# Reordering the opening of the expert (MoE) phase on the tensor and vector engines: router logits, first two experts, gate transposes and the b2 term

A Trainium2 kernel in raw Bass, reviewed for correctness before it was run.

## The reference

~~~python
import numpy as np
import jax
import jax.numpy as jnp
def _softmax(x, axis=-1):
    return jax.nn.softmax(x, axis=axis)
def _gelu(x):
    return jax.nn.gelu(x, approximate=True)
def _silu(x):
    return jax.nn.silu(x)
def _sigmoid(x):
    return jax.nn.sigmoid(x)
def _layernorm(x, axis=-1, eps=1e-05):
    m = jnp.mean(x, axis=axis, keepdims=True)
    v = jnp.var(x, axis=axis, keepdims=True)
    return (x - m) / jnp.sqrt(v + eps)
def _scatter_add(tgt, idx, src, axis=0):
    return tgt.at[idx].add(src)
def _segment_sum(src, seg, n):
    return jax.ops.segment_sum(src, seg, n)
kernel_name = 'mk_perceiver_d1_seqx_r8_a9fd08'
def setup_inputs(seed: int=0):
    np.random.seed(seed)
    _w = jnp.asarray
    def _rec_inputs():
        import jax
        import jax.numpy as jnp
        _rk = jax.random.key(seed)
        x = -0.0002928 + 1 * jax.random.normal(jax.random.fold_in(_rk, 1), (16, 64, 128), jnp.float32)
        _lenS = 64 - jax.random.randint(jax.random.fold_in(_rk, 7), (16,), 0, max(1, 64 // 4) + 1, jnp.int32)
        _lenS2 = 1601 - jax.random.randint(jax.random.fold_in(_rk, 8), (16,), 0, max(1, 1601 // 4) + 1, jnp.int32)
        _ctx_1024P = jax.random.normal(jax.random.fold_in(_rk, 11), (16, 16, 128), jnp.float32)
        _ctx_1024c = jax.random.dirichlet(jax.random.fold_in(_rk, 511), 0.3 * jnp.ones((16,), jnp.float32), (16, 1601))
        _ctx_1024t = jnp.einsum('bsk,bkd->bsd', _ctx_1024c, _ctx_1024P)
        _ctx_1024t = _ctx_1024t * jax.lax.rsqrt(jnp.mean(jnp.square(_ctx_1024t)) + 1e-12) * 0.953939
        ctx_1024 = -1.39393e-06 + 0.999914 * (_ctx_1024t + 0.3 * jax.random.normal(jax.random.fold_in(_rk, 611), (16, 1601, 128), jnp.float32))
        _validS = jnp.arange(64)[None, :] < _lenS[:, None]
        _validS2 = jnp.arange(1601)[None, :] < _lenS2[:, None]
        _causal = jnp.tril(jnp.ones((64, 64), dtype=bool))
        mask_BxSxS2_if1 = jnp.where(jnp.ones((16, 64, 1601), dtype=bool), 1, 0).astype(jnp.int32)
        return (x, ctx_1024, mask_BxSxS2_if1)
    x, ctx_1024, mask_BxSxS2_if1 = _rec_inputs()
    def _L0_xattn_setup():
        import jax, jax.numpy as jnp
        import numpy as np
        N_HEAD = 16
        N_FEAT = 128
        D_K = N_FEAT // N_HEAD
        key = jax.random.key(seed)
        ks = jax.random.split(key, 11)
        B, T1, T2 = (2, 256, 256)
        s = 0.02
        return {'query': jax.random.normal(ks[0], (B, T1, N_FEAT), jnp.float32), 'key_': jax.random.normal(ks[1], (B, T2, N_FEAT), jnp.float32), 'value': jax.random.normal(ks[2], (B, T2, N_FEAT), jnp.float32), 'mask': jnp.ones((B, T1, T2), jnp.int32), 'Wq': jax.random.normal(ks[3], (N_FEAT, N_FEAT), jnp.float32) * s, 'bq': jnp.zeros((N_FEAT,), jnp.float32), 'Wk': jax.random.normal(ks[4], (N_FEAT, N_FEAT), jnp.float32) * s, 'bk': jnp.zeros((N_FEAT,), jnp.float32), 'Wv': jax.random.normal(ks[5], (N_FEAT, N_FEAT), jnp.float32) * s, 'bv': jnp.zeros((N_FEAT,), jnp.float32), 'Wo': jax.random.normal(ks[6], (N_FEAT, N_FEAT), jnp.float32) * s, 'bo': jnp.zeros((N_FEAT,), jnp.float32)}
    _L0_xattn_all = _L0_xattn_setup()
    _L0_xattn_in = {k: v for k, v in _L0_xattn_all.items() if k in ('Wq', 'bq', 'Wk', 'bk', 'Wv', 'bv', 'Wo', 'bo')}
    del _L0_xattn_all
    def _L0_attn_setup():
        import jax, jax.numpy as jnp
        import numpy as np
        N_HEADS = 16
        KV_HEADS = 4
        D_HEAD = 64
        D_MODEL = 128
        NUM_BUCKETS = 32
        MAX_DISTANCE = 128
        def _relative_position_bucket(relative_position, num_buckets=NUM_BUCKETS, max_distance=MAX_DISTANCE):
            nb = num_buckets // 2
            rel_buckets = (relative_position > 0).astype(jnp.int32) * nb
            rp = jnp.abs(relative_position)
            max_exact = nb // 2
            is_small = rp < max_exact
            rp_safe = jnp.maximum(rp, 1).astype(jnp.float32)
            rp_large = max_exact + (jnp.log(rp_safe / max_exact) / np.log(max_distance / max_exact) * (nb - max_exact)).astype(jnp.int32)
            rp_large = jnp.minimum(rp_large, nb - 1)
            return rel_buckets + jnp.where(is_small, rp, rp_large)
        def compute_bias(rel_bias, q_len, k_len):
            context_pos = jnp.arange(q_len)[:, None]
            memory_pos = jnp.arange(k_len)[None, :]
            buckets = _relative_position_bucket(memory_pos - context_pos)
            values = rel_bias[buckets]
            return jnp.transpose(values, (2, 0, 1))[None]
        key = jax.random.key(seed)
        ks = jax.random.split(key, 6)
        scale = D_MODEL ** (-0.5)
        return {'hidden_states': jax.random.normal(ks[0], (4, 256, D_MODEL), jnp.float32), 'Wq': jax.random.normal(ks[1], (N_HEADS * D_HEAD, D_MODEL), jnp.float32) * scale, 'Wk': jax.random.normal(ks[2], (N_HEADS * D_HEAD, D_MODEL), jnp.float32) * scale, 'Wv': jax.random.normal(ks[3], (N_HEADS * D_HEAD, D_MODEL), jnp.float32) * scale, 'Wo': jax.random.normal(ks[4], (D_MODEL, N_HEADS * D_HEAD), jnp.float32) * scale, 'rel_bias': jax.random.normal(ks[5], (NUM_BUCKETS, N_HEADS), jnp.float32)}
    _L0_attn_all = _L0_attn_setup()
    _L0_attn_in = {k: v for k, v in _L0_attn_all.items() if k in ('Wq', 'Wk', 'Wv', 'Wo', 'rel_bias')}
    del _L0_attn_all
    def _L0_ffn_setup():
        import jax, jax.numpy as jnp
        import numpy as np
        NEG_INF = -1e+30
        def _moe_forward(x, router_w, router_b, w1, b1, w2, b2, top_k=2):
            B, S, D = x.shape
            E = router_w.shape[1]
            logits = jnp.einsum('bsd,de->bse', x, router_w) + router_b
            top_vals, top_idx = jax.lax.top_k(logits, top_k)
            keep = jax.nn.one_hot(top_idx, E, dtype=logits.dtype).sum(-2) > 0
            sparse_logits = jnp.where(keep, logits, NEG_INF)
            gating = jax.nn.softmax(sparse_logits, axis=-1)
            xf = x.reshape(-1, D)
            gf = gating.reshape(-1, E)
            h = jax.nn.relu(jnp.einsum('td,edh->eth', xf, w1) + b1[:, None, :])
            y = jnp.einsum('eth,ehd->etd', h, w2) + b2[:, None, :]
            out = jnp.einsum('etd,te->td', y, gf)
            return out.reshape(B, S, D)
        key = jax.random.key(seed)
        ks = jax.random.split(key, 5)
        B, S, D, E, H = (2, 256, 128, 8, 512)
        scale = 0.02
        return {'x': jax.random.normal(ks[0], (B, S, D), dtype=jnp.float32), 'router_w': jax.random.normal(ks[1], (D, E), dtype=jnp.float32) * scale, 'router_b': jnp.zeros((E,), dtype=jnp.float32), 'w1': jax.random.normal(ks[2], (E, D, H), dtype=jnp.float32) * scale, 'b1': jnp.zeros((E, H), dtype=jnp.float32), 'w2': jax.random.normal(ks[3], (E, H, D), dtype=jnp.float32) * scale, 'b2': jnp.zeros((E, D), dtype=jnp.float32)}
    _L0_ffn_all = _L0_ffn_setup()
    _L0_ffn_in = {k: v for k, v in _L0_ffn_all.items() if k in ('router_w', 'router_b', 'w1', 'b1', 'w2', 'b2')}
    del _L0_ffn_all
    return {'x': x, 'ctx_1024': ctx_1024, 'mask_BxSxS2_if1': mask_BxSxS2_if1, 'L0_xattn_Wq': _L0_xattn_in['Wq'], 'L0_xattn_bq': _L0_xattn_in['bq'], 'L0_xattn_Wk': _L0_xattn_in['Wk'], 'L0_xattn_bk': _L0_xattn_in['bk'], 'L0_xattn_Wv': _L0_xattn_in['Wv'], 'L0_xattn_bv': _L0_xattn_in['bv'], 'L0_xattn_Wo': _L0_xattn_in['Wo'], 'L0_xattn_bo': _L0_xattn_in['bo'], 'L0_attn_Wq': _L0_attn_in['Wq'], 'L0_attn_Wk': _L0_attn_in['Wk'], 'L0_attn_Wv': _L0_attn_in['Wv'], 'L0_attn_Wo': _L0_attn_in['Wo'], 'L0_attn_rel_bias': _L0_attn_in['rel_bias'], 'L0_ffn_router_w': _L0_ffn_in['router_w'], 'L0_ffn_router_b': _L0_ffn_in['router_b'], 'L0_ffn_w1': _L0_ffn_in['w1'], 'L0_ffn_b1': _L0_ffn_in['b1'], 'L0_ffn_w2': _L0_ffn_in['w2'], 'L0_ffn_b2': _L0_ffn_in['b2']}
def reference(x, ctx_1024, mask_BxSxS2_if1, L0_xattn_Wq, L0_xattn_bq, L0_xattn_Wk, L0_xattn_bk, L0_xattn_Wv, L0_xattn_bv, L0_xattn_Wo, L0_xattn_bo, L0_attn_Wq, L0_attn_Wk, L0_attn_Wv, L0_attn_Wo, L0_attn_rel_bias, L0_ffn_router_w, L0_ffn_router_b, L0_ffn_w1, L0_ffn_b1, L0_ffn_w2, L0_ffn_b2):
    import jax
    import jax.numpy as jnp
    def _L0_xattn_ref(query, key_, value, mask, Wq, bq, Wk, bk, Wv, bv, Wo, bo):
        import jax, jax.numpy as jnp
        import numpy as np
        N_HEAD = 16
        N_FEAT = 128
        D_K = N_FEAT // N_HEAD
        B = query.shape[0]
        def heads(x, W, b):
            y = x @ W + b
            return y.reshape(B, -1, N_HEAD, D_K).transpose(0, 2, 1, 3)
        q = heads(query, Wq, bq)
        k = heads(key_, Wk, bk)
        v = heads(value, Wv, bv)
        scale = jnp.sqrt(jnp.asarray(D_K, jnp.float32))
        scores = jnp.einsum('bhqd,bhkd->bhqk', q, k) / scale
        m = mask[:, None, :, :]
        scores = jnp.where(m > 0, scores, jnp.asarray(-10000.0, scores.dtype))
        attn = jax.nn.softmax(scores, axis=-1)
        x = jnp.einsum('bhqk,bhkd->bhqd', attn, v)
        x = x.transpose(0, 2, 1, 3).reshape(B, -1, N_FEAT)
        return x @ Wo + bo
    def _L0_attn_ref(hidden_states, Wq, Wk, Wv, Wo, rel_bias):
        import jax, jax.numpy as jnp
        import numpy as np
        N_HEADS = 16
        KV_HEADS = 4
        D_HEAD = 64
        D_MODEL = 128
        NUM_BUCKETS = 32
        MAX_DISTANCE = 128
        def _relative_position_bucket(relative_position, num_buckets=NUM_BUCKETS, max_distance=MAX_DISTANCE):
            nb = num_buckets // 2
            rel_buckets = (relative_position > 0).astype(jnp.int32) * nb
            rp = jnp.abs(relative_position)
            max_exact = nb // 2
            is_small = rp < max_exact
            rp_safe = jnp.maximum(rp, 1).astype(jnp.float32)
            rp_large = max_exact + (jnp.log(rp_safe / max_exact) / np.log(max_distance / max_exact) * (nb - max_exact)).astype(jnp.int32)
            rp_large = jnp.minimum(rp_large, nb - 1)
            return rel_buckets + jnp.where(is_small, rp, rp_large)
        def compute_bias(rel_bias, q_len, k_len):
            context_pos = jnp.arange(q_len)[:, None]
            memory_pos = jnp.arange(k_len)[None, :]
            buckets = _relative_position_bucket(memory_pos - context_pos)
            values = rel_bias[buckets]
            return jnp.transpose(values, (2, 0, 1))[None]
        B, N, _ = hidden_states.shape
        G = N_HEADS // KV_HEADS
        q = (hidden_states @ Wq.T).reshape(B, N, N_HEADS, D_HEAD).transpose(0, 2, 1, 3)
        k = (hidden_states @ Wk.T).reshape(B, N, N_HEADS, D_HEAD).transpose(0, 2, 1, 3)
        v = (hidden_states @ Wv.T).reshape(B, N, N_HEADS, D_HEAD).transpose(0, 2, 1, 3)
        gq = q.reshape(B, G, KV_HEADS, N, D_HEAD)
        gk = k.reshape(B, G, KV_HEADS, N, D_HEAD).mean(axis=1)
        gv = v.reshape(B, G, KV_HEADS, N, D_HEAD).mean(axis=1)
        scores = jnp.einsum('bghnd,bhsd->bhns', gq, gk)
        bias = compute_bias(rel_bias, N, N)
        gbias = bias.reshape(1, G, KV_HEADS, N, N).mean(axis=1)
        scores = scores + gbias
        attn = jax.nn.softmax(scores.astype(jnp.float32), axis=-1).astype(scores.dtype)
        out = jnp.einsum('bhns,bhsd->bhnd', attn, gv)
        out = out.transpose(0, 2, 1, 3).reshape(B, N, KV_HEADS * D_HEAD)
        out = jnp.tile(out, (1, 1, G))
        return out @ Wo.T
    def _L0_ffn_ref(x, router_w, router_b, w1, b1, w2, b2):
        import jax, jax.numpy as jnp
        import numpy as np
        NEG_INF = -1e+30
        def _moe_forward(x, router_w, router_b, w1, b1, w2, b2, top_k=2):
            B, S, D = x.shape
            E = router_w.shape[1]
            logits = jnp.einsum('bsd,de->bse', x, router_w) + router_b
            top_vals, top_idx = jax.lax.top_k(logits, top_k)
            keep = jax.nn.one_hot(top_idx, E, dtype=logits.dtype).sum(-2) > 0
            sparse_logits = jnp.where(keep, logits, NEG_INF)
            gating = jax.nn.softmax(sparse_logits, axis=-1)
            xf = x.reshape(-1, D)
            gf = gating.reshape(-1, E)
            h = jax.nn.relu(jnp.einsum('td,edh->eth', xf, w1) + b1[:, None, :])
            y = jnp.einsum('eth,ehd->etd', h, w2) + b2[:, None, :]
            out = jnp.einsum('etd,te->td', y, gf)
            return out.reshape(B, S, D)
        return _moe_forward(x, router_w, router_b, w1, b1, w2, b2, top_k=2)
    x = x + _L0_xattn_ref(_layernorm(x, axis=-1), ctx_1024, ctx_1024, mask_BxSxS2_if1, L0_xattn_Wq, L0_xattn_bq, L0_xattn_Wk, L0_xattn_bk, L0_xattn_Wv, L0_xattn_bv, L0_xattn_Wo, L0_xattn_bo)
    x = x + _L0_attn_ref(_layernorm(x, axis=-1), L0_attn_Wq, L0_attn_Wk, L0_attn_Wv, L0_attn_Wo, L0_attn_rel_bias)
    x = x + _L0_ffn_ref(_layernorm(x, axis=-1), L0_ffn_router_w, L0_ffn_router_b, L0_ffn_w1, L0_ffn_b1, L0_ffn_w2, L0_ffn_b2)
    return x
_drawn_inputs = setup_inputs
def setup_inputs(seed=0):
    import zlib
    import numpy as np
    out = dict(_drawn_inputs(seed))
    spreads = {'L0_xattn_bq': (0.0, 0.8),
     'L0_xattn_bk': (0.0, 0.8),
     'L0_xattn_bv': (0.0, 0.1),
     'L0_xattn_bo': (0.0, 0.1),
     'L0_ffn_router_b': (0.0, 0.1),
     'L0_ffn_b1': (0.0, 0.581),
     'L0_ffn_b2': (0.0, 0.1)}
    factors = {'L0_xattn_Wq': 8.0, 'L0_xattn_Wk': 8.0}
    for name, (base, spread) in spreads.items():
        noise = np.random.default_rng([zlib.crc32(name.encode()), seed]).standard_normal(out[name].shape)
        drawn = base * np.exp(spread * noise) if base else spread * noise
        out[name] = jnp.asarray(drawn.astype(out[name].dtype))
    for name, factor in factors.items():
        out[name] = (out[name] * factor).astype(out[name].dtype)
    return out
~~~

## The kernel before

This version passed the check below.

Parts that the change does not touch are left out, as marked.

~~~python
from contextlib import ExitStack
import concourse.bass as bass
from concourse import mybir
F32 = mybir.dt.float32
F32R = mybir.dt.float32r
BF16 = mybir.dt.bfloat16
I32 = mybir.dt.int32
U32 = mybir.dt.uint32
ALU = mybir.AluOpType
ACT = mybir.ActivationFunctionType
AX = mybir.AxisListType
P = 128
B, SQ, D, SK = 16, 64, 128, 1601
NH, DK = 16, 8
NG = 4
KS = 96
NT = -(-SK // P)
TAIL = SK - (NT - 1) * P
SKP = SK + SK % 2
CH = 4
CW = [512, 512, 512, TAIL]
NJ = 8
UNITS = CH * NJ
TOK = B * SQ
NTT = TOK // P
EPS = 1e-5
MASKED = -10000.0
MARK = -125.0 * 2.0 ** 60
MARK_TO_MASKED = 80.0 * 2.0 ** -60
CHUNK_STEPS = {0: (1, 3, 0), 1: (1, 3, 1), 2: (1, 3, 2), 3: (2, 0, 0), 4: (2, 0, 1), 5: (2, 0, 2),
               6: (2, 1, 0), 7: (2, 1, 1), 8: (2, 1, 2), 10: (2, 2, 0), 11: (2, 2, 1), 12: (2, 2, 2)}
UNIT_SLOTS = [1, 2, 3, 3, 3, 3, 4, 4, 5, 4, 0, 0, 0]
UNIT_AT = [sum(UNIT_SLOTS[:t]) for t in range(NT)]
MAX_SLOT = 10
RELOC = 2 * 6 * 16
def tile_rows(t):
    return P if t < NT - 1 else TAIL
def cross_attention(nc, io, keep):
    ou, xall, cst, ones = keep.ou, keep.x, keep.constants, keep.ones
    ctxb, ctail, mraw = keep.context, keep.tail, keep.mask_raw
    with ExitStack() as ctx:
        def sb(name, shape, dt=F32):
            return ctx.enter_context(nc.sbuf_tensor(name, shape, dt))
        def sem(name):
            return ctx.enter_context(nc.semaphore(name))
# ... lines 46 to 66 left out
        ajunk = xn[:, :, :].rearrange("p t d -> p (t d)").bitcast(BF16)[:, 0:SK]
        xnT = sb("x_normed_T", [P, TOK])
        bst = sb("ln_stats", [P, NTT, 6])
        bag = sb("ln_mean_var", [P, NTT, 2])
# ... lines 71 to 82 left out
        s2 = [ctx.enter_context(nc.psum_tensor(f"scores{i}", [P, 1024], F32)) for i in range(2)]
        s1 = [ctx.enter_context(nc.psum_tensor(f"scores_rows{i}", [P, 512], F32)) for i in range(2)]
        po = ctx.enter_context(nc.psum_tensor("out_acc", [P, 512], F32))
        pc = ctx.enter_context(nc.psum_tensor("chunk", [P, 512], F32))
# ... lines 87 to 132 left out
        FIRST_BANKS = s1 + [s2[k // 2][:, 512 * (k % 2):512 * (k % 2) + 512] for k in range(4)]
        def one(ap, b):
            return ap[b] if isinstance(b, int) else ap[bass.ds(b, 1)].squeeze(0)
        @block.sync
        def _(sp):
            sp.dma_start(xall[:, :, :], io["x"].rearrange("b s d -> (b s) d").rearrange("(t p) d -> p t d", p=P)).then_inc(x_landed, 16)
            sp.dma_start(cst[:, :], io["constants"]).then_inc(const_landed, 16)
            def load_ctx(b, par):
                src = one(io["ctx"], b)
                if not (isinstance(b, int) and b < 2):
                    sp.wait_ge(tp_ready, CH * (b - 1))
                sp.dma_start(ctxb[:, par, :, :, :].rearrange("p c j d -> p c (j d)"),
                             src[0:3 * 512, :].rearrange("(c p j) d -> p c (j d)", p=P, j=4)).then_inc(ctx_landed[par], 16)
                sp.dma_start(ctail[:, par, :], src[3 * 512:SK, :]).then_inc(ctx_landed[par], 16)
            def load_mask(b):
                if not (isinstance(b, int) and b < 1):
                    sp.wait_ge(mark_ready, b)
                for r in range(2):
                    sp.dma_start(mraw[SQ * r:SQ * r + SQ, :], one(io["mask"], b)).then_inc(mask_landed, 16)
            def relocate(b, par, half, roles=(0, 1, 2)):
                sp.wait_ge(klo_ready, CH * b + 2 * (half + 1))
                lo, hi = (0, 1024) if half == 0 else (1024, SK)
                if half == 0 and not (isinstance(b, int) and b < 2):
                    sp.wait_ge(scores_ready, NT * (b - 2) + 8)
                for role in roles:
# ... lines 158 to 204 left out
        def _(pool):
# ... lines 206 to 214 left out
            def spread(dst, b, ready):
                out = dst[0:KS, :].rearrange("p (g h q) -> p g h q", g=NG, h=4)
                for h in range(4):
                    op = pool.tensor_tensor(out[:, :, h, :], qr[0:KS, :, b * SQ:(b + 1) * SQ] if isinstance(b, int)
                                            else qr[0:KS, :, bass.ds(b * SQ, SQ)],
                                            bd[:, h:h + 1].unsqueeze(1).to_broadcast([KS, NG, SQ]), ALU.mult)
                op.then_inc(ready, 1)
            def marks(b, par):
                if not (isinstance(b, int) and b < 2):
                    pool.wait_ge(unit_done, UNITS * (b - 1))
                pool.wait_ge(mask_landed, 32 * (b + 1))
# ... lines 226 to 258 left out
        def _(act):
# ... lines 260 to 264 left out
            def chunk_copy(b, par, c, step, pc=pc):
# ... lines 266 to 274 left out
                elif step == 1:
                    act.wait_ge(kproj_ready, q + 1)
                    if not (isinstance(b, int) and b < 1):
                        act.wait_ge(reloc_landed[c // 2], RELOC * b)
                    nc.scalar.activation(st_hi[:, 512 * c:512 * c + w], pc[:, 0:w], ACT.Identity, bias=bk[:, 0:1]).then_inc(khi_ready, 1)
                else:
                    act.wait_ge(vproj_ready, q + 1)
                    if not (isinstance(b, int) and b < 2):
                        act.wait_ge(pv_done, NT * (b - 2) + min(4 * c + 3, NT - 1) + 3)
                    n = 4 if c < 3 else 1
# ... lines 285 to 323 left out
            def batch(b, par, chunks, pass1):
                for t in range(NT):
                    ahead, c, step = CHUNK_STEPS.get(t - 1, (9, 0, 0))
                    if (ahead == 1 and pass1) or (ahead == 2 and chunks):
                        chunk_copy(b + ahead, (par + ahead) % 2, c, step)
                    exp(b, par, t)
                    if t == 3 and pass1:
                        mark_sum(b + 1, 1 - par)
                if chunks:
# ... lines 333 to 340 left out
        def _(pe):
# ... lines 342 to 346 left out
            def query(g):
# ... lines 348 to 350 left out
                for n in range(2):
                    last = nc.tensor.matmul(s2[(g + 1) % 2][0:KS, 512 * n:512 * n + 512], wqr[:, g, :, :].rearrange("p r c -> p (r c)"),
                                            xnT[:, 512 * n:512 * n + 512], start=True, stop=True)
                last.then_inc(qp_ready, 1)
            def chunk(b, par, c, step, pc=pc):
                q = CH * b + c
                w = CW[c]
                if step == 0:
                    if c == 0:
                        pe.wait_ge(ctx_landed[par], 16 * (b - par) + 32)
                    if not isinstance(b, int) or b > 0:
                        pe.wait_ge(v_copied, q)
                    elif c >= 2:
# ... lines 364 to 377 left out
            def unit(b, par, k, banks=s1):
# ... lines 379 to 382 left out
                if k in (0, 2 * NJ):
                    pe.wait_ge(reloc_landed[c // 2], RELOC * (b + 1))
                if not (isinstance(b, int) and u < len(banks)):
                    pe.wait_ge(unit_done, u + 1 - len(banks))
                w = CW[c] + CW[c] % 2
# ... lines 388 to 393 left out
            def score_rows(par, t, p0, p1, first):
                k = (NT * par + t) % 2
                r = tile_rows(t)
                for g in range(NG):
                    last = nc.tensor.matmul(s2[k][0:r, 256 * g:256 * g + 256], kst[par][p0:p1, g, P * t:P * t + r],
                                            q2[par][p0:p1, 256 * g:256 * g + 256], start=first and g % 2 == 0, stop=True,
                                            skip_group_check=True)
                return last
# ... lines 402 to 418 left out
            def pv(b, par, t, half):
# ... lines 420 to 426 left out
                for c in range(4):
                    j = 4 * half + c
                    last = nc.tensor.matmul(po[32 * c:32 * c + 32, P * half:P * half + P], vx[0:r, par, t, 32 * j:32 * j + 32],
                                            probs[0:r, k, P * j:P * j + P], start=(t == 0 and half == 0), stop=(t == NT - 1), skip_group_check=True)
                if half == 1:
                    last.then_inc(pv_done, 1)
# ... lines 433 to 459 left out
            def batch(b, par, chunks, pass1):
# ... lines 461 to 464 left out
                for t in range(NT):
# ... lines 466 to 474 left out
                    ahead, c, step = CHUNK_STEPS.get(t, (9, 0, 0))
                    here = t < NT - 1 and ((ahead == 1 and pass1) or (ahead == 2 and chunks))
                    if here:
                        chunk(b + ahead, (par + ahead) % 2, c, step)
                    for k in fill:
                        unit(b + 1, 1 - par, k)
                    if t == MAX_SLOT and pass1:
                        max_rows(b + 1, 1 - par)
                pv(b, par, NT - 1, 0)
# ... lines 484 to 493 left out
        def _(dve):
# ... lines 495 to 525 left out
            def query_lo(g):
                dve.wait_ge(qhi_ready, g + 1)
                nc.vector.scalar_tensor_tensor(out=qr[64:96, g, :], in0=s2[(g + 1) % 2][64:96, :], scalar=bqr[64:96, g:g + 1],
                                               in1=qr[64:96, g, :], op0=ALU.add, op1=ALU.subtract).then_inc(qr_ready, 1)
            def key_lo(b, c, pc=pc):
                q = CH * b + c
                w = CW[c]
                dve.wait_ge(khi_ready, q + 1)
                nc.vector.scalar_tensor_tensor(out=st_lo[:, 512 * c:512 * c + w], in0=pc[:, 0:w], scalar=bk[:, 0:1],
                                               in1=st_hi[:, 512 * c:512 * c + w].bitcast(F32), op0=ALU.add,
                                               op1=ALU.subtract).then_inc(klo_ready, 1)
            def unit(b, par, k, banks=s1):
# ... lines 538 to 541 left out
                dve.sem_inc(dve_passed, 1)
                if banks is not s1 and k >= 2:
                    dve.wait_ge(unit_done, k - 1)
                nc.vector.tensor_tensor_reduce(out=sjunk[:, k % 2, 0:CW[c]], in0=banks[k % len(banks)][:, 0:CW[c]], in1=a1[par][:, 512 * c:512 * c + CW[c]],
                                               scale=1.0, scalar=-3.0e38, op0=ALU.add, op1=ALU.max,
                                               accum_out=mx[:, par, j, c:c + 1]).then_inc(unit_done, 1)
            def find_max(b, par):
# ... lines 549 to 556 left out
                dve.wait_ge(max_chain, n + 2)
                then(nc.vector.tensor_scalar(flr[:, 1:2], flr[:, 0:1], MASKED, None, ALU.add), 3)
                then(nc.vector.tensor_scalar(negm[:, :], mxr[:, :], flr[:, 1:2], -1.0, ALU.max, ALU.mult), 4)
                then(nc.vector.tensor_copy(mh[:, 0:NJ].bitcast(F32R), negm[:, :]), 5)
# ... lines 561 to 567 left out
            dve.wait_ge(xnT_ready, 1)
            nc.vector.tensor_copy(xnT[:, :], s2[0][:, :]).then_inc(xnT_copied, 1)
            query_lo(0)
            query_lo(1)
# ... lines 572 to 582 left out
            def batch(pair, par, chunks, pass1):
                b = 2 * pair + par
                for t in range(NT):
                    fill = list(range(UNIT_AT[t], UNIT_AT[t] + UNIT_SLOTS[t])) if pass1 else []
                    ahead, c, step = CHUNK_STEPS.get(t - 1, (9, 0, 0))
                    if step == 1 and ((ahead == 1 and pass1) or (ahead == 2 and chunks)):
                        key_lo(b + ahead, c)
                    for k in fill:
                        unit(b + 1, 1 - par, k)
                    if t == MAX_SLOT - 1 and pass1:
                        find_max(b + 1, 1 - par)
                    if t == MAX_SLOT + 1 and pass1:
                        copy_max(b + 1, 1 - par)
                dve.wait_ge(pv_done, NT * (b + 1) + 2)
                nc.vector.tensor_copy(ou[:, pair, :, par, :] if isinstance(b, int) else ou[:, bass.ds(pair, 1), :, par, :].squeeze(1),
                                      po[:, 0:2 * P].rearrange("p (k q) -> p k q", q=SQ)).then_inc(out_bank_free, 1)
            with dve.Fori(0, B // 2 - 1) as i:
# ... lines 600 to 603 left out
KVH, DH = 4, 64
GA = 4
NE, NHID = 8, 512
HC = NHID // P
NBKT = 32
FAR = -1.0e30
def self_attention(nc, io, keep):
# ... lines 611 to 613 left out
    with ExitStack() as ctx:
        def sb(name, shape, dt=F32):
            return ctx.enter_context(nc.sbuf_tensor(name, shape, dt))
        def sem(name):
            return ctx.enter_context(nc.semaphore(name))
# ... lines 619 to 632 left out
        xn = sb("x_normed_b", [P, NTT, D])
        xnT = sb("x_normed_T_b", [P, TOK])
        qT = sb("attn_q_T", [P, KVH, TOK])
        kT = sb("attn_k_T", [P, 2, TOK])
# ... lines 637 to 645 left out
        wide = [ctx.enter_context(nc.psum_tensor(f"bank_pair{i}", [P, 1024], F32)) for i in range(2)]
        ps = [None] * 4 + [ctx.enter_context(nc.psum_tensor(f"bank{i}", [P, 512], F32)) for i in range(4, 8)]
# ... lines 648 to 697 left out
        def _(pool):
            pool.wait_ge(weights.landed, 16 * weights.count)
            pool.tensor_tensor(x[:, :, :], x[:, :, :], weights.bo.unsqueeze(1).to_broadcast([P, NTT, P]), ALU.add).then_inc(bo_added, 1)
            for k in range(2):
                pool.tensor_tensor(pair_sum[:, k, :, :], weights.qkv[:, :, 2 * k, :], weights.qkv[:, :, 2 * k + 1, :], ALU.add)
                op = pool.tensor_tensor(pair_sum_o[:, k, :], weights.o[:, 2 * k, :], weights.o[:, 2 * k + 1, :], ALU.add)
            op.then_inc(pool_seq, 1)
            pool.wait_ge(pool_seq, 1)
            pool.tensor_tensor(wsum[:, 0:3, :], pair_sum[:, 0, :, :], pair_sum[:, 1, :, :], ALU.add)
            pool.tensor_tensor(wsum[:, 3, :], pair_sum_o[:, 0, :], pair_sum_o[:, 1, :], ALU.add).then_inc(sums_ready, 1)
            pool.wait_ge(sums_ready, 1)
            for h in range(KVH):
# ... lines 710 to 754 left out
        def _(pe):
# ... lines 756 to 811 left out
            def project_tokens(th):
                pe.wait_ge(xnT_copied, th + 1)
                for k in range(4):
                    if th == 0 and k == 1:
                        pe.wait_ge(far_set, 2)
                    if th == 0 and k == 2:
                        pe.wait_ge(x1_ready, NTT // 2)
                    if th == 1:
                        pe.wait_ge(proj_copied, k + 1)
                    nc.tensor.matmul(ps[4 + k][:, :], wT[:, k // 2, P * (k % 2):P * (k % 2) + P], xnT[:, 512 * th:512 * th + 512],
                                     start=True, stop=True).then_inc(proj_ready, 1)
                for m in range(2 * th, 2 * th + 2):
                    if m >= 2:
                        pe.wait_ge(v_copied, m - 1)
                    for n in range(2):
                        t = 2 * m + n
                        last = nc.tensor.matmul(half_bank(m % 2)[:, 256 * n:256 * n + 256], xnT[:, P * t:P * t + P], wT[:, 2, :], start=True, stop=True)
                    last.then_inc(v_ready, 1)
            project_tokens(0)
# ... lines 831 to 876 left out
        def _(dve):
# ... lines 878 to 882 left out
            dve.wait_ge(weights.landed, 16 * weights.count)
            link(nc.vector.tensor_reduce(rbm[:, :], weights.rel_bias.rearrange("b (g h) -> b h g", g=GA), axis=AX.X, op=ALU.add))
            nc.vector.tensor_scalar(rbm[:, :], rbm[:, :], 0.25, None, ALU.mult).then_inc(rbm_ready, 1)
            nc.vector.memset(bias[:, :, :], FAR).then_inc(far_set, 1)
            dve.wait_ge(rel_ready, 1)
            nc.vector.tensor_copy(rel[:, 0:2 * SQ - 1], ps[7][0:KVH, 0:2 * SQ - 1]).then_inc(rel_copied, 1)
            def normalise(m):
# ... lines 890 to 901 left out
                nc.vector.tensor_tensor(on[:, 2 * m:2 * m + 2, :], on[:, 2 * m:2 * m + 2, :], weights.bv.unsqueeze(1).to_broadcast([P, 2, P]),
                                        ALU.add).then_inc(o_normed, 1)
            def residual(m):
                dve.wait_ge(y1_ready, m + 1)
                if m == 0:
                    dve.wait_ge(bo_added, 1)
                nc.vector.tensor_tensor(x[:, 2 * m:2 * m + 2, :], x[:, 2 * m:2 * m + 2, :],
                                        ps[6 + m % 2][:, 0:2 * P].rearrange("p (n d) -> p n d", n=2), ALU.add).then_inc(x1_ready, 1)
            def statistics(hf):
                dve.wait_ge(x1_ready, 2 * hf + 2)
# ... lines 912 to 934 left out
            dve.wait_ge(xnT_ready, 1)
            nc.vector.tensor_copy(xnT[:, 0:512], half_bank(2)).then_inc(xnT_copied, 1)
            norm(1)
            dve.wait_ge(bias_ready, 1)
# ... lines 939 to 949 left out
            dve.wait_ge(xnT_ready, 2)
            nc.vector.tensor_copy(xnT[:, 512:1024], half_bank(3)).then_inc(xnT_copied, 1)
            copy_values(2)
            copy_values(3)
            for n in range(NTT + 4):
                if n < NTT:
                    dve.wait_ge(s_ready, n + 1)
                    nc.vector.tensor_tensor(sc[:, n, :, :], ps[4 + n % 4][:, :].rearrange("p (h k) -> p h k", h=KVH),
                                            bias[:, :, :], ALU.add).then_inc(s_biased, 1)
                    dve.wait_ge(s_biased, n + 1)
                    nc.vector.tensor_reduce(ngm[:, n, :], sc[:, n, :, :], axis=AX.X, op=ALU.max, negate=True).then_inc(max_ready, 1)
# ... lines 961 to 966 left out
                if n >= 4:
                    t = n - 4
                    dve.wait_ge(y2_ready, t + 1)
                    nc.vector.tensor_tensor(x[:, t, :], x[:, t, :], half_bank(2 + t % 2)[:, 256:256 + P], ALU.add).then_inc(keep.x2_ready, 1)
                    if t == NTT // 2:
                        dve.wait_ge(keep.x2_ready, NTT // 2)
# ... lines 973 to 978 left out
def experts(nc, io, keep):
# ... lines 980 to 982 left out
    with ExitStack() as ctx:
        def sb(name, shape, dt=F32):
            return ctx.enter_context(nc.sbuf_tensor(name, shape, dt))
        def sem(name):
            return ctx.enter_context(nc.semaphore(name))
        ew = keep.expert_weights
        w1, w2, b1r, b2, rw, rbb = ew.w1, ew.w2, ew.b1_rows, ew.b2, ew.router_w, ew.router_b
        c_landed, w1_landed, w2_landed = ew.small_landed, ew.w1_landed, ew.w2_landed
        bst, bag, rstd = keep.stats, keep.mean_var, keep.rstd
# ... lines 992 to 996 left out
        xn = sb("x_normed_c", [P, NTT, D])
        xnT = sb("x_normed_T_c", [P, TOK])
        iota = sb("expert_numbers", [P, NE])
        lg = sb("logits", [P, NTT, NE])
# ... lines 1001 to 1006 left out
        gate = sb("gates", [P, NTT, NE])
        gT = sb("gates_T", [NE, TOK])
        hT = sb("hidden", [P, 2, HC, TOK])
        ps = [ctx.enter_context(nc.psum_tensor(f"moe_bank{i}", [P, 512], F32)) for i in range(8)]
        dve_seq = sem("moe_dve_seq")
# ... lines 1012 to 1021 left out
        xnT_copied = sem("moe_xnT_copied")
        logits_ready = sem("logits_ready")
        shifted = sem("logits_shifted")
        exp_ready = sem("gates_exp_ready")
        gates_ready = sem("gates_ready")
        gT_ready = sem("gT_ready")
        gT_copied = sem("gT_copied")
        b2_ready = sem("b2_ready")
        h_ready = sem("h_ready")
        h_copied = sem("h_copied")
        y_ready = sem("y_ready")
        y_added = sem("y_added")
        stored = sem("out_stored")
        block = ctx.enter_context(nc.Block())
        @block.sync
        def _(sp):
# ... lines 1038 to 1045 left out
            for g in range(2):
                sp.wait_ge(y_added, 2 * NE + g)
                sp.dma_start(out_d[:, 4 * g:4 * g + 4, :], x[:, 4 * g:4 * g + 4, :]).then_inc(stored, 16)
            sp.wait_ge(stored, 32)
        @block.gpsimd
        def _(pool):
            pool.iota(iota[:, :], pattern=[[1, NE]], base=0, channel_multiplier=0,
                      allow_small_or_imprecise_dtypes=True).then_inc(iota_ready, 1)
            def split(e, par):
                pool.wait_ge(w1_landed[par], 8 * (e - par) + 16)
                if not (isinstance(e, int) and e < 2):
                    pool.wait_ge(h_ready, 8 * (e - 1))
                pool.sem_inc(pool_passed, 1)
                pool.tensor_copy(w1h[:, par, :], w1[:, par, :]).then_inc(w1_rounded, 1)
                pool.wait_ge(w1_rounded, e + 1)
                pool.tensor_tensor(w1l[:, par, :], w1[:, par, :], w1h[:, par, :].bitcast(F32), ALU.subtract).then_inc(w1_split, 1)
            split(0, 0)
            split(1, 1)
            with pool.Fori(1, NE // 2) as i:
                split(2 * i, 0)
                split(2 * i + 1, 1)
        @block.scalar
        def _(act):
            act.wait_ge(keep.var_ready, 2)
            h = NTT // 2
            nc.scalar.activation(rstd[:, h:], bag[:, h:, 1], ACT.Sqrt, bias=eps).then_inc(keep.std_ready, 1)
            for k in range(2):
                act.wait_ge(xnT_ready, k + 1)
                nc.scalar.activation(xh[:, 512 * k:512 * k + 512], ps[k][:, :], ACT.Copy).then_inc(xh_ready, 1)
            act.wait_ge(b1_ready, 1)
            nc.scalar.activation(b1[:, :], ps[4][:, 0:NE * HC], ACT.Copy).then_inc(b1_copied, 1)
            act.wait_ge(shifted, 1)
            nc.scalar.activation(gate[:, :, :], lg[:, :, :], ACT.Exp).then_inc(exp_ready, 1)
            act.wait_ge(b1_copied, 1)
            def relu(e, par):
                for k in range(8):
                    c, th = divmod(k, 2)
                    col = b1[:, HC * e + c:HC * e + c + 1] if isinstance(e, int) else b1[:, bass.ds(HC * e + c, 1)]
                    if k == 0 and not (isinstance(e, int) and e < 2):
                        act.wait_ge(y_ready, 2 * (e - 1))
                    act.wait_ge(h_ready, 8 * e + k + 1)
                    act.sem_inc(act_passed, 1)
                    nc.scalar.activation(hT[:, par, c, 512 * th:512 * th + 512], ps[k % 4][:, :], ACT.Relu, bias=col).then_inc(h_copied, 1)
            relu(0, 0)
            relu(1, 1)
            with act.Fori(1, NE // 2) as i:
                relu(2 * i, 0)
                relu(2 * i + 1, 1)
        @block.tensor
        def _(pe):
            pe.wait_ge(c_landed, 64)
            nc.tensor.transpose(ps[4][:, 0:NE * HC], b1r[:, :], ident[0:NE * HC, 0:NE * HC]).then_inc(b1_ready, 1)
            for n in range(NTT):
                pe.wait_ge(xn_ready, n + 1)
                last = nc.tensor.transpose(ps[n // 4][:, P * (n % 4):P * (n % 4) + P], xn[:, n, :], ident)
                if n % 4 == 3:
                    last.then_inc(xnT_ready, 1)
            pe.wait_ge(xnT_copied, 2)
            for n in range(NTT):
                last = nc.tensor.matmul(ps[5][:, NE * n:NE * n + NE], xnT[:, P * n:P * n + P], rw[:, :], start=True, stop=True)
            last.then_inc(logits_ready, 1)
            def hidden(e, par):
                pe.wait_ge(w1_split, e + 1)
                for k in range(8):
                    c, th = divmod(k, 2)
                    if not (isinstance(e, int) and 8 * e + k < 4):
                        pe.wait_ge(h_copied, 8 * e + k - 3)
                    hi, lo = w1h[:, par, P * c:P * c + P], w1l[:, par, P * c:P * c + P]
                    cols = slice(512 * th, 512 * th + 512)
                    nc.tensor.matmul(ps[k % 4][:, :], hi, xh[:, cols], start=True, stop=False)
                    nc.tensor.matmul(ps[k % 4][:, :], hi, xl[:, cols], start=False, stop=False)
                    nc.tensor.matmul(ps[k % 4][:, :], lo, xh[:, cols], start=False, stop=True).then_inc(h_ready, 1)
            def combine(e, par):
                pe.wait_ge(w2_landed[par], 8 * (e - par) + 16)
                pe.wait_ge(h_copied, 8 * e + 8)
                for g in range(2):
                    if not (isinstance(e, int) and e == 0):
                        pe.wait_ge(y_added, 2 * e + g)
                    for n in range(4 * g, 4 * g + 4):
                        for c in range(HC):
                            last = nc.tensor.matmul(ps[6 + g][:, P * (n % 4):P * (n % 4) + P], hT[:, par, c, P * n:P * n + P],
                                                    w2[:, par, c, :], start=(c == 0), stop=(c == HC - 1))
                    last.then_inc(y_ready, 1)
            hidden(0, 0)
            pe.wait_ge(gates_ready, 1)
            for n in range(NTT):
                last = nc.tensor.transpose(ps[4 + n // 4][0:NE, P * (n % 4):P * (n % 4) + P], gate[:, n, :], ident)
            last.then_inc(gT_ready, 1)
            pe.wait_ge(gT_copied, 1)
            for n in range(NTT):
                last = nc.tensor.matmul(ps[6 + n // 4][:, P * (n % 4):P * (n % 4) + P], gT[:, P * n:P * n + P], b2[:, :], start=True, stop=True)
            last.then_inc(b2_ready, 1)
            hidden(1, 1)
            pe.wait_ge(y_added, 1)
            combine(0, 0)
            with pe.Fori(1, NE // 2) as i:
                hidden(2 * i, 0)
                combine(2 * i - 1, 1)
                hidden(2 * i + 1, 1)
                combine(2 * i, 0)
            combine(NE - 1, 1)
        @block.vector
        def _(dve):
            seq = [0]
            def link(op):
                seq[0] += 1
                op.then_inc(dve_seq, 1)
                dve.wait_ge(dve_seq, seq[0])
            def norm(hf):
                dve.wait_ge(keep.std_ready, hf + 1)
                h = 4 * hf
                link(nc.vector.reciprocal(rstd[:, h:h + 4], rstd[:, h:h + 4]))
                for n in range(h, h + 4):
                    nc.vector.tensor_scalar(xn[:, n, :], x[:, n, :], bag[:, n, 0:1], rstd[:, n:n + 1], ALU.subtract, ALU.mult).then_inc(xn_ready, 1)
            dve.wait_ge(keep.x2_ready, NTT)
            for n in range(NTT // 2, NTT):
                last = nc.vector.bn_stats(bst[:, n, :], x[:, n, :])
            link(last)
            for n in range(NTT // 2, NTT):
                last = nc.vector.bn_aggr(bag[:, n, :], bst[:, n, :])
            last.then_inc(keep.var_ready, 1)
            norm(0)
            norm(1)
            for k in range(2):
                cols = slice(512 * k, 512 * k + 512)
                dve.wait_ge(xh_ready, k + 1)
                nc.vector.tensor_copy(xnT[:, cols], ps[k][:, :])
                nc.vector.tensor_tensor(xl[:, cols], ps[k][:, :], xh[:, cols].bitcast(F32), ALU.subtract).then_inc(xnT_copied, 1)
            dve.wait_ge(c_landed, 64)
            dve.wait_ge(logits_ready, 1)
            link(nc.vector.tensor_tensor(lg[:, :, :], ps[5][:, 0:NTT * NE].rearrange("p (n e) -> p n e", e=NE),
                                         rbb[:, :].unsqueeze(1).to_broadcast([P, NTT, NE]), ALU.add))
            for n in range(NTT):
                op = nc.vector.max(top[:, n, :], lg[:, n, :])
            link(op)
            for n in range(NTT):
                op = nc.vector.max_index(idx[:, n, :], top[:, n, :], lg[:, n, :])
            link(op)
            link(nc.vector.tensor_copy(idf[:, :, :], idx[:, :, :]))
            nc.vector.tensor_tensor(lg[:, :, :], lg[:, :, :], top[:, :, 0:1].to_broadcast([P, NTT, NE]), ALU.subtract).then_inc(shifted, 1)
            dve.wait_ge(iota_ready, 1)
            numbers = iota[:, :].unsqueeze(1).to_broadcast([P, NTT, NE])
            nc.vector.tensor_tensor(kp[:, :, :], numbers, idf[:, :, 0:1].to_broadcast([P, NTT, NE]), ALU.is_equal)
            link(nc.vector.tensor_tensor(eq[:, :, :], numbers, idf[:, :, 1:2].to_broadcast([P, NTT, NE]), ALU.is_equal))
            link(nc.vector.tensor_tensor(kp[:, :, :], kp[:, :, :], eq[:, :, :], ALU.add))
            dve.wait_ge(exp_ready, 1)
            link(nc.vector.tensor_tensor(gate[:, :, :], gate[:, :, :], kp[:, :, :], ALU.mult))
            link(nc.vector.tensor_reduce(gs[:, :], gate[:, :, :], axis=AX.X, op=ALU.add))
            link(nc.vector.reciprocal(gs[:, :], gs[:, :]))
            nc.vector.tensor_tensor(gate[:, :, :], gate[:, :, :], gs[:, :].unsqueeze(2).to_broadcast([P, NTT, NE]), ALU.mult).then_inc(gates_ready, 1)
            dve.wait_ge(gates_ready, 1)
            dve.wait_ge(gT_ready, 1)
            for k in range(2):
                op = nc.vector.tensor_copy(gT[:, 512 * k:512 * k + 512], ps[4 + k][0:NE, :])
            op.then_inc(gT_copied, 1)
            dve.wait_ge(b2_ready, 1)
            for k in range(2):
                op = nc.vector.tensor_tensor(x[:, 4 * k:4 * k + 4, :], x[:, 4 * k:4 * k + 4, :], ps[6 + k][:, :].rearrange("p (n d) -> p n d", n=4), ALU.add)
            op.then_inc(y_added, 1)
            dve.wait_ge(y_added, 1)
            def add(e):
                for g in range(2):
                    dve.wait_ge(y_ready, 2 * e + g + 1)
                    if not (isinstance(e, int) and e == 0):
                        dve.wait_ge(y_added, 2 * e + g)
                    for n in range(4 * g, 4 * g + 4):
                        col = gate[:, n, e:e + 1] if isinstance(e, int) else gate[:, n, bass.ds(e, 1)]
                        op = nc.vector.scalar_tensor_tensor(out=x[:, n, :], in0=ps[6 + g][:, P * (n % 4):P * (n % 4) + P], scalar=col,
                                                            in1=x[:, n, :], op0=ALU.mult, op1=ALU.add)
                    op.then_inc(y_added, 1)
            add(0)
            with dve.Fori(0, NE - 1) as i:
                add(i + 1)
class Kept:
    pass
class AttentionWeights:
    def __init__(self, context, tail, mask_raw, landed):
        flat = context[:, :, :, :, :].rearrange("p a c j d -> p (a c j d)")
        self.qkv = flat.rearrange("p (w g m) -> p w g m", w=3, g=GA)
        raw = mask_raw[:, :].bitcast(F32)
        self.o = raw[:, 0:1024].rearrange("p (g c) -> p g c", g=GA)
        self.out1 = raw[:, 1024:1152]
        self.bv = raw[:, 1152:1280]
        self.bo = raw[:, 1280:1408]
        self.flip = raw[0:SQ, 1408:1536]
        self.rel_bias = raw[0:NBKT, 1536:1552]
        self.onehot = tail[0:NBKT, 0, 0:2 * SQ - 1]
        self.landed = landed
        self.count = 10
    def load(self, sp, io):
        for k, name in enumerate(("aWq", "aWk", "aWv")):
            sp.dma_start(self.qkv[:, k, :, :].rearrange("r g (h m) -> r (g h) m", h=2),
                         io[name].rearrange("(b r) m -> r b m", r=P)).then_inc(self.landed, 16)
        sp.dma_start(self.onehot, io["bucket_onehot"]).then_inc(self.landed, 16)
    def load_rest(self, sp, io):
        sp.dma_start(self.o.rearrange("p g c -> p (g c)"), io["aWo"]).then_inc(self.landed, 16)
        sp.dma_start(self.out1, io["Wo"]).then_inc(self.landed, 16)
        sp.dma_start(self.bv, io["bv"].unsqueeze(0).to_broadcast([P, P])).then_inc(self.landed, 16)
        sp.dma_start(self.bo, io["bo"].unsqueeze(0).to_broadcast([P, P])).then_inc(self.landed, 16)
        sp.dma_start(self.flip, io["flip"]).then_inc(self.landed, 16)
        sp.dma_start(self.rel_bias, io["rel_bias"]).then_inc(self.landed, 16)
class ExpertWeights:
    def __init__(self, sb, sem):
        self.w1 = sb("w1", [P, 2, NHID])
        self.w2 = sb("w2", [P, 2, HC, D])
        self.b1_rows = sb("b1_rows", [NE * HC, P])
        self.b2 = sb("b2", [NE, D])
        self.router_w = sb("router_w", [P, NE])
        self.router_b = sb("router_b_rows", [P, NE])
        self.small_landed = sem("moe_small_landed")
        self.w1_landed = [sem(f"w1_landed{i}") for i in range(2)]
        self.w2_landed = [sem(f"w2_landed{i}") for i in range(2)]
    def load_first(self, sp, io):
        sp.dma_start(self.router_w[:, :], io["router_w"]).then_inc(self.small_landed, 16)
        sp.dma_start(self.router_b[:, :], io["router_b"].unsqueeze(0).to_broadcast([P, NE])).then_inc(self.small_landed, 16)
        sp.dma_start(self.b1_rows[:, :], io["b1"].rearrange("e (c p) -> (e c) p", p=P)).then_inc(self.small_landed, 16)
        sp.dma_start(self.b2[:, :], io["b2"]).then_inc(self.small_landed, 16)
        for e in range(2):
            sp.dma_start(self.w1[:, e, :], io["w1"][e]).then_inc(self.w1_landed[e], 16)
            sp.dma_start(self.w2[:, e, :, :], io["w2"][e].rearrange("(c p) n -> p c n", p=P)).then_inc(self.w2_landed[e], 16)
def perceiver_program(nc, io):
    keep = Kept()
    with ExitStack() as ctx:
        def sb(name, shape, dt=F32):
            return ctx.enter_context(nc.sbuf_tensor(name, shape, dt))
# ... lines 1271 to 1277 left out
        keep.x2_ready = ctx.enter_context(nc.semaphore("x2_ready"))
        keep.weights = AttentionWeights(keep.context, keep.tail, keep.mask_raw, ctx.enter_context(nc.semaphore("attn_w_landed")))
        cross_attention(nc, io, keep)
        keep.expert_weights = ExpertWeights(sb, lambda name: ctx.enter_context(nc.semaphore(name)))
# ... lines 1282 to 1284 left out
        keep.var_ready = ctx.enter_context(nc.semaphore("moe_var_ready"))
        keep.std_ready = ctx.enter_context(nc.semaphore("moe_std_ready"))
# ... lines 1287 to 1305 left out
_INS = {"x": "x", "ctx_1024": "ctx", "mask_BxSxS2_if1": "mask", "L0_xattn_Wq": "Wq", "L0_xattn_bq": "bq",
        "L0_xattn_Wk": "Wk", "L0_xattn_bk": "bk", "L0_xattn_Wv": "Wv", "L0_xattn_bv": "bv", "L0_xattn_Wo": "Wo",
        "L0_xattn_bo": "bo", "L0_attn_Wq": "aWq", "L0_attn_Wk": "aWk", "L0_attn_Wv": "aWv", "L0_attn_Wo": "aWo",
        "L0_attn_rel_bias": "rel_bias", "L0_ffn_router_w": "router_w", "L0_ffn_router_b": "router_b",
        "L0_ffn_w1": "w1", "L0_ffn_b1": "b1", "L0_ffn_w2": "w2", "L0_ffn_b2": "b2"}
def kernel(**inputs):
    import numpy as _np
# ... lines 1313 to 1316 left out
    for name, short in _INS.items():
        arrays[f"in_{name}"] = a = _np.ascontiguousarray(inputs[name])
        io[short] = nc.dram_tensor(f"in_{name}", a.shape, mybir.dt.from_np(a.dtype), kind="ExternalInput").ap()
    for name, a in shape_constants().items():
        arrays[f"shape_{name}"] = a
        io[name] = nc.dram_tensor(f"shape_{name}", a.shape, mybir.dt.from_np(a.dtype), kind="ExternalInput").ap()
    io["out"] = nc.dram_tensor("out", (B, SQ, D), F32, kind="ExternalOutput").ap()
# ... lines 1324 to 1327 left out
~~~

## The change

The change takes the gate computation off the tensor engine's critical path at the start of the expert phase. The tensor engine goes from the normalised activations straight into expert 0's hidden layer, then does the router matmuls, expert 1's hidden layer and expert 0's output, so the vector engine's top-2 and softmax work overlaps with matmuls. The gate-weighted b2 term moves after expert 0's contribution and into banks 4 and 5, which leaves banks 6 and 7 to the expert outputs. The `y_added` counts are rearranged so that expert 0 contributes two, the b2 term the third, and later experts keep their old targets.

~~~diff
--- before.py
+++ after.py
@@ -1100,11 +1100,8 @@
                 last = nc.tensor.transpose(ps[n // 4][:, P * (n % 4):P * (n % 4) + P], xn[:, n, :], ident)
                 if n % 4 == 3:
                     last.then_inc(xnT_ready, 1)
             pe.wait_ge(xnT_copied, 2)
-            for n in range(NTT):
-                last = nc.tensor.matmul(ps[5][:, NE * n:NE * n + NE], xnT[:, P * n:P * n + P], rw[:, :], start=True, stop=True)
-            last.then_inc(logits_ready, 1)
             def hidden(e, par):
                 pe.wait_ge(w1_split, e + 1)
                 for k in range(8):
                     c, th = divmod(k, 2)
@@ -1126,19 +1123,21 @@
                             last = nc.tensor.matmul(ps[6 + g][:, P * (n % 4):P * (n % 4) + P], hT[:, par, c, P * n:P * n + P],
                                                     w2[:, par, c, :], start=(c == 0), stop=(c == HC - 1))
                     last.then_inc(y_ready, 1)
             hidden(0, 0)
+            for n in range(NTT):
+                last = nc.tensor.matmul(ps[5][:, NE * n:NE * n + NE], xnT[:, P * n:P * n + P], rw[:, :], start=True, stop=True)
+            last.then_inc(logits_ready, 1)
+            hidden(1, 1)
+            combine(0, 0)
             pe.wait_ge(gates_ready, 1)
             for n in range(NTT):
                 last = nc.tensor.transpose(ps[4 + n // 4][0:NE, P * (n % 4):P * (n % 4) + P], gate[:, n, :], ident)
             last.then_inc(gT_ready, 1)
             pe.wait_ge(gT_copied, 1)
             for n in range(NTT):
-                last = nc.tensor.matmul(ps[6 + n // 4][:, P * (n % 4):P * (n % 4) + P], gT[:, P * n:P * n + P], b2[:, :], start=True, stop=True)
+                last = nc.tensor.matmul(ps[4 + n // 4][:, P * (n % 4):P * (n % 4) + P], gT[:, P * n:P * n + P], b2[:, :], start=True, stop=True)
             last.then_inc(b2_ready, 1)
-            hidden(1, 1)
-            pe.wait_ge(y_added, 1)
-            combine(0, 0)
             with pe.Fori(1, NE // 2) as i:
                 hidden(2 * i, 0)
                 combine(2 * i - 1, 1)
                 hidden(2 * i + 1, 1)
@@ -1192,29 +1191,30 @@
             link(nc.vector.tensor_tensor(gate[:, :, :], gate[:, :, :], kp[:, :, :], ALU.mult))
             link(nc.vector.tensor_reduce(gs[:, :], gate[:, :, :], axis=AX.X, op=ALU.add))
             link(nc.vector.reciprocal(gs[:, :], gs[:, :]))
             nc.vector.tensor_tensor(gate[:, :, :], gate[:, :, :], gs[:, :].unsqueeze(2).to_broadcast([P, NTT, NE]), ALU.mult).then_inc(gates_ready, 1)
-            dve.wait_ge(gates_ready, 1)
-            dve.wait_ge(gT_ready, 1)
-            for k in range(2):
-                op = nc.vector.tensor_copy(gT[:, 512 * k:512 * k + 512], ps[4 + k][0:NE, :])
-            op.then_inc(gT_copied, 1)
-            dve.wait_ge(b2_ready, 1)
-            for k in range(2):
-                op = nc.vector.tensor_tensor(x[:, 4 * k:4 * k + 4, :], x[:, 4 * k:4 * k + 4, :], ps[6 + k][:, :].rearrange("p (n d) -> p n d", n=4), ALU.add)
-            op.then_inc(y_added, 1)
-            dve.wait_ge(y_added, 1)
             def add(e):
                 for g in range(2):
                     dve.wait_ge(y_ready, 2 * e + g + 1)
-                    if not (isinstance(e, int) and e == 0):
+                    if not isinstance(e, int):
                         dve.wait_ge(y_added, 2 * e + g)
                     for n in range(4 * g, 4 * g + 4):
                         col = gate[:, n, e:e + 1] if isinstance(e, int) else gate[:, n, bass.ds(e, 1)]
                         op = nc.vector.scalar_tensor_tensor(out=x[:, n, :], in0=ps[6 + g][:, P * (n % 4):P * (n % 4) + P], scalar=col,
                                                             in1=x[:, n, :], op0=ALU.mult, op1=ALU.add)
                     op.then_inc(y_added, 1)
+            dve.wait_ge(gates_ready, 1)
             add(0)
+            dve.wait_ge(gT_ready, 1)
+            for k in range(2):
+                op = nc.vector.tensor_copy(gT[:, 512 * k:512 * k + 512], ps[4 + k][0:NE, :])
+            op.then_inc(gT_copied, 1)
+            dve.wait_ge(b2_ready, 1)
+            dve.wait_ge(y_added, 2)
+            for k in range(2):
+                op = nc.vector.tensor_tensor(x[:, 4 * k:4 * k + 4, :], x[:, 4 * k:4 * k + 4, :], ps[4 + k][:, :].rearrange("p (n d) -> p n d", n=4), ALU.add)
+            op.then_inc(y_added, 1)
+            dve.wait_ge(y_added, 3)
             with dve.Fori(0, NE - 1) as i:
                 add(i + 1)
 class Kept:
     pass
~~~

## The check

The check is the build for the chip, then a run in the instruction-level simulator with its race detector on. The run must end, and the outputs must be finite and agree with the reference within bounds. The ways it can end:

A. it passes
B. a data race: two accesses to the same memory (SBUF, PSUM or DRAM) that nothing orders, a PSUM bank conflict among them
C. a semaphore race: a wait that different increments can meet, or an increment or clear that is not ordered with a wait and can change what the wait sees
D. deadlock or hang: instructions wait on each other for ever, whether the build finds the cycle, the simulator stops, or the run times out
E. NaN or inf turns up in an output or on the way
F. wrong values: finite, but they differ from the reference by more than the check allows
G. a read of memory that was never written or still holds another tile's data, or an access out of bounds
H. the build refuses the kernel: no space, an operand or instruction that the hardware rules do not allow, or a check of the builder such as low-precision accumulation
I. the chip stops the program with an error

## The review, before the run

The largest risk is the new tensor-engine order set against the ScalarE order, which the diff does not touch. The two streams have to be walked together.

**Tensor engine.** After `pe.wait_ge(xnT_copied, 2)` it now enters `hidden(0, 0)`. The guard there is `if not (isinstance(e, int) and 8 * e + k < 4): pe.wait_ge(h_copied, 8 * e + k - 3)`.
- For e=0, steps k=0..3 fill `ps[0]` to `ps[3]` with no wait and raise `h_ready` to 4.
- At k=4 the wait is `h_copied >= 1`, because `ps[0]` is being reused.
- The router matmuls with `last.then_inc(logits_ready, 1)` come only after all eight steps.

**ScalarE.** `h_copied` is incremented only by the activation inside `relu`. The stream before `relu(0, 0)` includes, in this order, the two `xh` copies, the b1 copy, `act.wait_ge(shifted, 1)`, the Exp into `gate`, `act.wait_ge(b1_copied, 1)`, then `relu(0, 0)`. No relu can issue until `shifted` reaches 1.

**VectorE.** `shifted` is incremented by the subtract on `lg`. That follows `dve.wait_ge(logits_ready, 1)` in program order.

The cycle is closed:
- PE at k=4 waits for `h_copied >= 1`.
- ACT waits for `shifted >= 1` before its first relu.
- DVE waits for `logits_ready >= 1` before it can produce `shifted`.
- PE increments `logits_ready` only after k=7.

Each engine executes its own waits in program order. The Trainium skill's PSUM page says the ScalarE and VectorE queues are strict FIFO and that matmuls start and complete in program order, so nothing slips past a wait. The stuck values are `h_ready`=4, `h_copied`=0, `logits_ready`=0, `shifted`=0. Four hidden banks cannot hold eight steps without a relu. In the old order the logits were issued before `hidden(0, 0)`, so `shifted` arrived while the first four steps ran.

The rest of the change, checked for an earlier fault:
- `y_added`: `add(0)` gives 1 and 2, b2 gives 3, and `add(e)` gives 2e+2+g. The total is 17, and the store waits of 16 and 17 match.
- `combine(1)` waits for 2 and 3, while `add(0)` is complete at 2. It is at least as strict as needed. `combine(2)` waits for 4 and 5, the increments of `add(1)`.
- `x` ordering: the b2 add waits for `y_added >= 2`, and the loop is entered after `y_added >= 3`. In `add(e)`, from e=2 on, `2 * e + g` covers the previous writer of that half. The two halves of `add(0)` are disjoint.
- Banks 4 and 5: transposes into them follow `gates_ready`, which follows the reads of the logits and the b1 copy. The b2 matmuls follow `gT_copied`, and the DVE read follows `b2_ready`.
- Banks 6 and 7: `combine(0, 0)` is now their first user in this phase, so dropping `pe.wait_ge(y_added, 1)` is sound.
- `gate` is read by `add(0)` after `dve.wait_ge(gates_ready, 1)`.
- `y_ready` counts are unchanged, 2 per expert.
- The first four hidden steps write `ps[0]` to `ps[3]` after `xnT_copied` reaches 2, which follows the reads of `ps[0]` and `ps[1]`. No race is reached before the stall.
- Shapes, dtypes and matmul flags are unchanged. The arithmetic only reorders one addition.

The least trustworthy place is `hidden(0, 0)` standing ahead of the logits matmuls while ACT keeps `act.wait_ge(shifted, 1)` ahead of `relu(0, 0)`. Either the logits can be issued before step k=4, or the Exp can move behind `relu(0, 0)`.

A 2%, B 1%, C 1%, D 94%, E 0.5%, F 0.5%, G 0.5%, H 0.5%, I 0%.

Forecast: D

## The result

The version deadlocked.

~~~text
DeadlockException: Deadlock detected!
simulate(): machine quiescent with 53 timeline(s) still parked — deadlock:
  core 0 I-4741: parked on SemWait { wait: SyncWait { sync_type: semaphore, id: 216, ant_name: Some("y_ready"), wait_mode: sem_ge_reg, wait_value: None, wait_reg: Some("SP_tmp_4738") }, receive_overhead_ns: 0 }
  core 0 I-4791: parked on SemWait { wait: SyncWait { sync_type: semaphore, id: 214, ant_name: Some("h_ready"), wait_mode: sem_ge_reg, wait_value: None, wait_reg: Some("Pool_tmp_4788") }, receive_overhead_ns: 8 }
  core 0 I-4818: parked on SemWait { wait: SyncWait { sync_type: semaphore, id: 208, ant_name: Some("logits_shifted"), wait_mode: sem_ge_imm, wait_value: Some(1), wait_reg: None }, receive_overhead_ns: 8 }
  core 0 I-4821: parked on DeviceAcquire { device: Engine { engine: Activation, component: WAIT_STAGE }, role: OTHER, parts: DeviceParts { mask: 65535, mode: 0 } }
  core 0 I-5054: parked on DeviceAcquire { device: Engine { engine: PE, component: WAIT_STAGE }, role: OTHER, parts: DeviceParts { mask: 65535, mode: 0 } }
  core 0 I-5054: parked on SemWait { wait: SyncWait { sync_type: semaphore, id: 215, ant_name: Some("h_copied"), wait_mode: sem_ge_imm, wait_value: Some(1), wait_reg: None }, receive_overhead_ns: 29 }
  core 0 I-5055: parked on DeviceAcquire { device: Engine { engine: PE, component: WAIT_STAGE }, role: OTHER, parts: DeviceParts { mask: 65535, mode: 0 } }
  core 0 I-5056: parked on DeviceAcquire { device: Engine { engine: PE, component: WAIT_STAGE }, role: OTHER, parts: DeviceParts { mask: 65535, mode: 0 } }
  core 0 I-5058: parked on DeviceAcquire { device: Engine { engine: PE, component: WAIT_STAGE }, role: OTHER, parts: DeviceParts { mask: 65535, mode: 0 } }
  core 0 I-5059: parked on DeviceAcquire { device: Engine { engine: PE, component: WAIT_STAGE }, role: OTHER, parts: DeviceParts { mask: 65535, mode: 0 } }
  core 0 I-5060: parked on DeviceAcquire { device: Engine { engine: PE, component: WAIT_STAGE }, role: OTHER, parts: DeviceParts { mask: 65535, mode: 0 } }
  core 0 I-5062: parked on DeviceAcquire { device: Engine { engine: PE, component: WAIT_STAGE }, role: OTHER, parts: DeviceParts { mask: 65535, mode: 0 } }
  core 0 I-5063: parked on DeviceAcquire { device: Engine { engine: PE, component: WAIT_STAGE }, role: OTHER, parts: DeviceParts { mask: 65535, mode: 0 } }
  core 0 I-5069: par
~~~

## The repair

A later version passed the same check. Against the failing version:

~~~diff
--- before.py
+++ after.py
@@ -1068,31 +1068,31 @@
         def _(act):
             act.wait_ge(keep.var_ready, 2)
             h = NTT // 2
             nc.scalar.activation(rstd[:, h:], bag[:, h:, 1], ACT.Sqrt, bias=eps).then_inc(keep.std_ready, 1)
             for k in range(2):
                 act.wait_ge(xnT_ready, k + 1)
                 nc.scalar.activation(xh[:, 512 * k:512 * k + 512], ps[k][:, :], ACT.Copy).then_inc(xh_ready, 1)
             act.wait_ge(b1_ready, 1)
             nc.scalar.activation(b1[:, :], ps[4][:, 0:NE * HC], ACT.Copy).then_inc(b1_copied, 1)
-            act.wait_ge(shifted, 1)
-            nc.scalar.activation(gate[:, :, :], lg[:, :, :], ACT.Exp).then_inc(exp_ready, 1)
             act.wait_ge(b1_copied, 1)
             def relu(e, par):
                 for k in range(8):
                     c, th = divmod(k, 2)
                     col = b1[:, HC * e + c:HC * e + c + 1] if isinstance(e, int) else b1[:, bass.ds(HC * e + c, 1)]
                     if k == 0 and not (isinstance(e, int) and e < 2):
                         act.wait_ge(y_ready, 2 * (e - 1))
                     act.wait_ge(h_ready, 8 * e + k + 1)
                     act.sem_inc(act_passed, 1)
                     nc.scalar.activation(hT[:, par, c, 512 * th:512 * th + 512], ps[k % 4][:, :], ACT.Relu, bias=col).then_inc(h_copied, 1)
             relu(0, 0)
+            act.wait_ge(shifted, 1)
+            nc.scalar.activation(gate[:, :, :], lg[:, :, :], ACT.Exp).then_inc(exp_ready, 1)
             relu(1, 1)
             with act.Fori(1, NE // 2) as i:
                 relu(2 * i, 0)
                 relu(2 * i + 1, 1)
         @block.tensor
         def _(pe):
             pe.wait_ge(c_landed, 64)
             nc.tensor.transpose(ps[4][:, 0:NE * HC], b1r[:, :], ident[0:NE * HC, 0:NE * HC]).then_inc(b1_ready, 1)
             for n in range(NTT):
~~~

## Which parts matter

Each of these was run through the same check:

- only the part of the repair at lines 1077 to 1078 (from `act.wait_ge(shifted, 1)`) of the failing version: deadlocked, as before
- only the part of the repair at lines 1090 to 1090 (from `relu(1, 1)`) of the failing version: deadlocked, as before

## Why

The fault is a cycle of three waits on three engines. The change creates it by moving the router matmuls behind `hidden(0, 0)` while the ScalarE stream stays as it was. In the code order of each engine:

- **Tensor engine:** inside `hidden(0, 0)`, `pe.wait_ge(h_copied, 8 * e + k - 3)` comes first. The router matmuls, which end in `last.then_inc(logits_ready, 1)`, come after the whole call.
- **ScalarE:** `act.wait_ge(shifted, 1)` and the Exp come first. `relu(0, 0)`, whose activations carry `.then_inc(h_copied, 1)`, comes after.
- **VectorE:** `dve.wait_ge(logits_ready, 1)` comes first. The subtract on `lg` that ends in `.then_inc(shifted, 1)` comes after.

`hidden` uses four banks, `ps[k % 4]`. For e=0 the guard `8 * e + k < 4` lets steps 0 to 3 run without a wait. Step 4 reuses `ps[0]` and waits for 0 + 4 - 3 = 1. That first relu stands behind `shifted`. `shifted` stands behind `logits_ready`, and `logits_ready` stands behind steps 4 to 7 of the same `hidden(0, 0)`. None of the three can move.

The tool's lines fit. I-5054 waits for `h_copied` with immediate value 1, and among the tensor engine's waits on `h_copied` only step 4 of `hidden(0, 0)` asks for 1. I-4818 waits for `logits_shifted` with immediate value 1, which is the ScalarE wait. The other instructions parked on the Activation and PE `WAIT_STAGE` fit ones held up behind those two.

The waits on `h_ready` (Pool) and `y_ready` (SP) are consequences. Pool's wait takes its value from a register, so it belongs to the loop. Its first target is 8 * (2 - 1) = 8, while `h_ready` can reach only 4.

In the version before the change, the router matmuls stood ahead of `hidden(0, 0)`. `shifted` could then be reached whatever step 4 was waiting for.

The repair moves the wait on `shifted` and the Exp from before `relu(0, 0)` to between `relu(0, 0)` and `relu(1, 1)`. After the b1 copy, the first eight relus then wait only for `b1_copied` and `h_ready`. `hidden(0, 0)` ends, the logits are issued, and `shifted` follows. The second expert does not close a new cycle. Its steps 0 to 3 wait for `h_copied` of 5 to 8, all of which `relu(0, 0)` supplies. Its step 4 waits for 9, which needs `relu(1, 1)` and so the Exp, but the logits are already issued by then. This is a cure, since the circular dependence is gone.

The two parts are needed together, and the runs decide that. With only the addition after `relu(0, 0)`, the old wait still stands before it, and the run deadlocked. With only the removal at lines 1077 to 1078, the run deadlocked too. By the code, nothing then increments `exp_ready`, so `dve.wait_ge(exp_ready, 1)` never ends, and `pe.wait_ge(gates_ready, 1)` waits on it. The messages of these two runs are not printed, so this second stall is read from the code.

The move of the b2 term to `ps[4 + n // 4]`, the new `y_added` counts and the place of `add(0)` have nothing to do with the fault. The repair leaves them as they are, and the repaired version passed.

The printed list breaks off before any line that shows VectorE's wait on `logits_ready`. That link is inferred from the code. Issuing the router matmuls before step 4, with ScalarE unchanged, would also break the cycle (not run).

## On a chip

A chip would hang as well, since no timing can satisfy the three waits. This rests on the code and on the Trainium skill's "Debugging Trainium Hangs", which names an unsatisfiable set of semaphore waits as a cause of hangs and describes the execute ending in a timeout status; no run on a chip is shown.

## The review in hindsight

The review was right, and the deciding step was to walk the unchanged ScalarE stream beside the changed tensor-engine stream. It counted that "At k=4 the wait is `h_copied >= 1`" and that "No relu can issue until `shifted` reaches 1". Both waits stand in the tool's list, each with value 1. Of its two remedies, moving the Exp behind `relu(0, 0)` is the repair that passed. Issuing the logits earlier in the changed kernel was not run.

There is one small flaw. "so `shifted` arrived while the first four steps ran" is a claim about timing that nothing shown supports and that the argument does not need. The old order was safe because `shifted` did not depend on any step of `hidden(0, 0)` past the wait, however long it took to arrive. The final values it listed, `h_ready`=4 among them, follow from the code but are not in the printed output.

## What to carry to other kernels

When work on one engine is moved later, list the semaphores it raises and follow each through the other engines' streams, in their unchanged code order, until the chain ends or comes back to a wait the moved work now stands behind. A loop that cycles through N buffers runs only N steps before it needs its consumer, so anything that the looping engine itself must issue for the consumer's earlier waits has to be issued before the step that first reuses a buffer. When a wait and the instruction it guards move together, remove the old place and add the new one: here either half alone still deadlocked.
